# A change to a kernel

A Trainium2 kernel in raw Bass. Each change is traced through the code before it is run; then its result is given, and at the end why.

## The inputs

From the reference program:

~~~python
kernel_name = 'mk_gnn_preln_d4_gnn_r8_7b6047'
~~~

The reference program's inputs, by name, type and shape:

~~~text
x: float32 [6250, 128]
src: int32 [200000]
dst: int32 [200000]
edge_attr_20: float32 [200000, 20]
edge_type_64: int32 [200000]
edge_weight1: float32 [200000, 1]
L0_gnn_W1: float32 [128, 128]
L0_gnn_b1: float32 [128]
L0_gnn_W2: float32 [128, 128]
L0_gnn_b2: float32 [128]
L1_gnn_W_in: float32 [128, 128]
L1_gnn_W_f1: float32 [20, 128]
L1_gnn_b_f1: float32 [128]
L1_gnn_W_f2: float32 [128, 128]
L1_gnn_b_f2: float32 [128]
L1_gnn_W_o1: float32 [128, 128]
L1_gnn_b_o1: float32 [128]
L1_gnn_W_o2: float32 [128, 128]
L1_gnn_b_o2: float32 [128]
L2_gnn_Wl: float32 [128, 128]
L2_gnn_bl: float32 [128]
L2_gnn_Wr: float32 [128, 128]
L2_gnn_br: float32 [128]
L2_gnn_We: float32 [1, 128]
L2_gnn_att: float32 [128]
L2_gnn_bias_out: float32 [128]
L2_gnn_bn_gamma: float32 [128]
L2_gnn_bn_beta: float32 [128]
L3_gnn_rel_embed_weight: float32 [64, 128]
L3_gnn_W: float32 [128, 128]
~~~

## The kernel

This version passes the check below. Parts that the changes do not touch are left out, as marked.

~~~python
from contextlib import ExitStack
import concourse.bass as bass
from concourse import mybir
F32 = mybir.dt.float32
BF16 = mybir.dt.bfloat16
I32 = mybir.dt.int32
ALU = mybir.AluOpType
ACT = mybir.ActivationFunctionType
AX = mybir.AxisListType.X
P = 128
NODES = 6250
D = 128
# ... lines 13 to 19 left out
KG = 4
GE = KG * P
U = 4
NG = (EDGES // GE + 1 + WIN + U - 1) // U * U
# ... lines 24 to 29 left out
RW = 4
# ... lines 31 to 39 left out
NL = NG + 5 * U
# ... lines 41 to 51 left out
        self.counts = {}
# ... lines 53 to 60 left out
def program(nc, x, src, dst, attr, etype, weight, W1, b1, W2, b2, W_in, W_f1, b_f1, W_f2, b_f2,
# ... lines 62 to 64 left out
    def sb(stack, name, shape, dt=F32):
        return stack.enter_context(nc.sbuf_tensor(name, shape, dt))
# ... lines 67 to 72 left out
    with top:
# ... lines 74 to 88 left out
        iota_b = sb(top, "iota_b", [P, P], BF16)
        iota_f, half_less = sb(top, "iota_f", [P, P]), sb(top, "half_less", [P, WP + 1])
        ident = sb(top, "ident", [P, P])
        ident_b = sb(top, "ident_b", [P, P], BF16)
        own_b, far_b = sb(top, "own_b", [P, P], BF16), sb(top, "far_b", [P, P], BF16)
        before = sb(top, "before", [P, P])
        ones = sb(top, "ones", [P, P])
        ones_b = sb(top, "ones_b", [P, P], BF16)
        store = sb(top, "list_store", [P, 14 * NL])
# ... lines 98 to 114 left out
        rel2 = sb(top, "rel2", [P, 2 * D], BF16)
        part_id = sb(top, "part_id", [P, 2])
# ... lines 117 to 124 left out
        k.nc, k.since, k.link, k.chain, k.linked, k.sem, k.sb, k.pb = nc, since, link, chain, linked, sem, sb, pb
# ... lines 126 to 128 left out
        k.iota_b, k.iota_f, k.half_less, k.ident, k.ident_b, k.own_b, k.far_b = iota_b, iota_f, half_less, ident, ident_b, own_b, far_b
        k.pair_lists, k.pair_bases, k.softs, k.wrows, k.gtable = pair_lists, pair_bases, softs, wrows, gtable
        k.before, k.ones, k.ones_b, k.glist, k.gbase = before, ones, ones_b, glist, gbase
        k.gsame = gsame
        k.plan, k.pbase, k.pfresh, k.store = plan, pbase, pfresh, store
# ... lines 134 to 136 left out
        k.rel, k.W_f1, k.b_f1 = rel, W_f1, b_f1
        k.weights, k.rows, k.wide, k.w_f1, k.bf1, k.rel2, k.part_id = weights, rows, wide, w_f1, bf1, rel2, part_id
        k.bf2 = bf2
        k.banks = pb(top, "banks", [P, 8, 512])
        k.psum = [k.banks[:, i, :] for i in range(8)]
# ... lines 142 to 148 left out
        k.near = sb(top, "near", [P, WP, 3 * D], BF16)
# ... lines 150 to 197 left out
def pack_edges(k, kept):
    nc, link, sb = k.nc, k.link, k.sb
# ... lines 200 to 203 left out
    xs, hs, acc, near = k.xs, k.hs, k.acc, k.near
# ... lines 205 to 471 left out
        earlier, owned, attr_out, wt_back, wt_free = sem("earlier"), sem("owned"), sem("attr_out"), sem("wt_back"), sem("wt_free")
# ... lines 473 to 577 left out
        sb = lambda name, shape, dt=F32: k.sb(own, "lists_" + name, shape, dt)
# ... lines 579 to 668 left out
        sb = lambda name, shape: k.sb(own, "sum_" + name, shape)
# ... lines 670 to 853 left out
def fresh_rows(k, near_W, near_bias=None, table_W=None, table_bias=None, rows=None):
# ... lines 855 to 859 left out
    with ExitStack() as own:
        sb = lambda name, shape, dt=F32: k.sb(own, f"{near_W}_{name}", shape, dt)
# ... lines 862 to 865 left out
        turn_ps, near_ps, table_ps = k.psum[0:2], k.psum[2:4], k.psum[4:6]
        spread = lambda b, n: wide[b][:, :].unsqueeze(1).to_broadcast([P, n, D])
# ... lines 868 to 986 left out
def clear(k):
    sems = [*k.stage.values(), *k.rows_in]
# ... lines 989 to 995 left out
class Counts:
    def __init__(self, eng):
        self.eng, self.kept = eng, {}
    def turn(self):
        self.kept = {}
# ... lines 1001 to 1008 left out
        self.sems = [k.stage[name] for name in leads]
# ... lines 1010 to 1012 left out
    def start(self, eng, *sems):
        for sem in sems:
            eng.sem_inc(sem, CREDIT - self.lead[sem.name])
    def wait(self, eng, now, sem, g, a, behind=0):
        eng.wait_ge(sem, now(g, a - behind + 1 + CREDIT - self.lead[sem.name]))
# ... lines 1018 to 1042 left out
def skewed(eng, *stages, counts=None, turn=U, total=NG, exact=False, first=None):
    most = max(lead for lead, _ in stages)
    for n in range(-most, 0):
        for lead, stage in stages:
            if n + lead >= 0:
                stage(0, n + lead)
    if first:
        first()
    whole = (total - 2 * turn) // turn * turn if exact else total
    with eng.Fori(0, whole, turn) as g:
        if counts:
            counts.turn()
        for u in range(turn):
            for lead, stage in stages:
                stage(g, u + lead)
    for n in range(whole, total):
        for lead, stage in stages:
            if n + lead < total:
                stage(0, n + lead)
# ... lines 1062 to 1090 left out
def sum_targets(k):
    nc = k.nc
    LOAD, SENT, FREE = 10, 3, 0
    FETCH, HOT, SUM, ADD = 6, 2, 1, 0
    TAKE, ATTR, HIDDEN, POSITIVE, SOFT, STORE = 10, 7, 6, 5, 1, 0
    S, H = 2 * U, U
    stages = Stages(k, dict(rel_ready=HOT, onehot_ready=HOT, summed=SUM, added=ADD, kept=ADD, attr_turned=ATTR, attrT_ready=ATTR,
# ... lines 1098 to 1102 left out
    wait, start = stages.wait, stages.start
    loads_in, gathered = k.loads_in, k.gathered
    s_load, s_gather = [k.since(x) for x in loads_in], [k.since(x) for x in gathered]
    with ExitStack() as own:
        sb = lambda name, shape, dt=F32: k.sb(own, "t_" + name, shape, dt)
# ... lines 1108 to 1114 left out
        rows, ends, rel = sb("rows", [P, S, KG, RW]), sb("ends", [P, S, KG, RW]), sb("rel", [P, H, KG])
# ... lines 1116 to 1133 left out
        def slot_count(now, g, a, each, base=0):
# ... lines 1135 to 1138 left out
        with nc.Block() as block:
# ... lines 1140 to 1265 left out
            def _(act):
# ... lines 1267 to 1277 left out
                def keep(g, a):
# ... lines 1279 to 1283 left out
                    nc.scalar.activation(k.acc[:, w, 0:D], cur[:, a % U, :].unsqueeze(1), ACT.Copy).then_inc(kept, 1)
# ... lines 1285 to 1293 left out
                def turn_attr(g, a):
# ... lines 1295 to 1298 left out
                    nc.scalar.activation(attr_t[:, a % 2, :], attr_ps[a % 2], ACT.Copy).then_inc(attrT_ready, 1)
                def sizes(g, a):
# ... lines 1301 to 1310 left out
                    if a % U == U - 1:
                        four = slice(u - U + 1, u + 1)
                        wait(act, now, size_ready, g, a)
                        nc.scalar.activation(size[:, four, :], size[:, four, :], ACT.Exp, scale=-1.0).then_inc(exps_ready, U)
                def store(g, a):
# ... lines 1316 to 1327 left out
            def _(pe):
# ... lines 1329 to 1334 left out
                def total(g, a):
# ... lines 1336 to 1339 left out
                    wait(pe, now, added, g, a, 2)
# ... lines 1341 to 1345 left out
                    last.then_inc(summed, 1)
# ... lines 1347 to 1366 left out
def sum_messages(k):
    nc, o = k.nc, 1
    LOAD, HOT, SUM, ADD = 6, 2, 1, 0
    S, H = 2 * U, U
    stages = Stages(k, dict(onehot_ready=HOT, summed=SUM, added=ADD, kept=ADD))
    onehot_ready, summed, added, kept = stages.sems
    wait, start = stages.wait, stages.start
    loads_in, by_pool = k.loads_in, k.gathered
    s_load, s_pool = [k.since(x) for x in loads_in], [k.since(x) for x in by_pool]
    with ExitStack() as own:
        rows, hot = k.sb(own, "m_rows", [P, S, KG, MW]), k.sb(own, "m_hot", [P, H, KG, P])
        cur = k.sb(own, "m_cur", [P, U, D])
        spread = [P, KG, P]
        with nc.Block() as block:
            @block.sync
            def _(sp):
                now = Counts(sp)
                def load(g, a):
                    if a % 2 == 0:
                        wait(sp, now, summed, g, a, S)
# ... lines 1387 to 1393 left out
            def _(pool):
                now = Counts(pool)
                def load(g, a):
                    if a % 2:
                        wait(pool, now, summed, g, a, S)
# ... lines 1399 to 1406 left out
            def _(dve):
# ... lines 1408 to 1411 left out
                def one_hot(g, a):
# ... lines 1413 to 1415 left out
                    wait(dve, now, summed, g, a, H)
# ... lines 1417 to 1420 left out
                def add(g, a):
                    u = a % U
                    wait(dve, now, summed, g, a)
                    wait(dve, now, added, g, a, 1)
                    wait(dve, now, kept, g, a, U)
                    nc.vector.scalar_tensor_tensor(cur[:, u, :], cur[:, (u - 1) % U, :], k.gsame[:, bass.ds(g + a, 1)],
                                                   k.psum[a % 2][:, 0:D], ALU.mult, ALU.add).then_inc(added, 1)
                skewed(dve, (HOT, one_hot), (ADD, add), counts=now, turn=S)
            @block.scalar
            def _(act):
                now = Counts(act)
                start(act, kept)
                def keep(g, a):
                    wait(act, now, added, g, a)
                    act.sem_inc(k.loading, 1)
                    wait(act, now, kept, g, a, 1)
                    act.sem_inc(k.loading, 1)
                    w = window(act, k, o, g + a)
                    nc.scalar.activation(k.acc[:, w, 0:D], cur[:, a % U, :].unsqueeze(1), ACT.Copy).then_inc(kept, 1)
                skewed(act, (ADD, keep), counts=now, turn=S)
            @block.tensor
            def _(pe):
                now = Counts(pe)
                start(pe, summed)
                def total(g, a):
                    u = a % S
                    wait(pe, now, onehot_ready, g, a)
                    wait(pe, now, added, g, a, 2)
# ... lines 1449 to 1451 left out
                    last.then_inc(summed, 1)
# ... lines 1453 to 1455 left out
def filter_messages(k):
    nc = k.nc
    HOT, TURN, FILTER, MESSAGE = 5, 4, 1, 0
    LOAD, SENT, FREE, S = 7, 3, 0, 2 * U
    stages = Stages(k, dict(rel_ready=HOT, onehot_ready=HOT, onehot_turned=TURN, onehotT_ready=TURN, far_ready=FILTER, filter_ready=FILTER,
                            carried=MESSAGE, message_ready=MESSAGE + 1))
    rel_ready, onehot_ready, onehot_turned, onehotT_ready, far_ready, filter_ready, carried, message_ready = stages.sems
    wait, start = stages.wait, stages.start
# ... lines 1464 to 1467 left out
    with ExitStack() as own:
        sb = lambda name, shape, dt=F32: k.sb(own, "f_" + name, shape, dt)
        base, group, same = k.pbase[0], sb("group", [P, NL]), sb("same", [P, NL])
        rows, pos = sb("rows", [P, S, KG, RW]), sb("pos", [P, S, KG], I32)
        rel, hot, hot_t = sb("rel", [P, S, KG]), sb("hot", [P, U, KG, P], BF16), sb("hot_t", [P, U, GE], BF16)
# ... lines 1473 to 1477 left out
        hot_ps, far_ps, filter_ps = k.psum[0].bitcast(BF16)[:, 0:GE], k.psum[4:6], k.psum[6:8]
# ... lines 1479 to 1483 left out
        def slot_count(now, g, a, each, base=0):
            return now(g, base + each * (a // S + 1), each // S)
        with nc.Block() as block:
            @block.sync
            def _(sp):
                now = Counts(sp)
                sp.dma_start(group[:, :], k.pair_bases[0, 1:2, :].broadcast_to([P, NL])).then_inc(planned, 16)
# ... lines 1491 to 1529 left out
            def _(dve):
# ... lines 1531 to 1548 left out
                def one_hot(g, a):
# ... lines 1550 to 1554 left out
                    wait(dve, now, onehot_turned, g, a, U)
# ... lines 1556 to 1558 left out
                def message(g, a):
# ... lines 1560 to 1572 left out
                    for q in range(KG):
                        span = slice(q * D, (q + 1) * D)
# ... lines 1575 to 1587 left out
            def _(act):
# ... lines 1589 to 1600 left out
                def turn(g, a):
                    wait(act, now, onehot_turned, g, a)
                    nc.scalar.activation(hot_t[:, a % U, :], hot_ps, ACT.Copy).then_inc(onehotT_ready, 1)
# ... lines 1604 to 1617 left out
                act.dma_start(k.gbase[:, :], k.bases[1:2, :].broadcast_to([P, NL])).then_inc(list_in, 16)
                act.dma_start(k.plan[1][:, :, :], k.pair_lists[1:2, 0:3, :]).then_inc(list_in, 16)
                act.dma_start(k.pbase[1][:, :], k.pair_bases[1, 0:1, :].broadcast_to([P, NL])).then_inc(list_in, 16)
            @block.tensor
            def _(pe):
# ... lines 1623 to 1625 left out
                def turn(g, a):
                    wait(pe, now, onehot_ready, g, a)
                    wait(pe, now, onehotT_ready, g, a, 1)
                    for q in range(KG):
                        last = nc.tensor.transpose(hot_ps[:, q * P:(q + 1) * P], hot[:, a % U, q, :], k.ident_b[:, :])
                    last.then_inc(onehot_turned, 1)
                def filters(g, a):
# ... lines 1633 to 1635 left out
                    wait(pe, now, onehotT_ready, g, a)
                    for q in range(KG):
                        span = slice(q * P, (q + 1) * P)
# ... lines 1639 to 1652 left out
def near_rows(pe, k, o, g, ps, hot_t, ready, value, stop=True):
# ... lines 1654 to 1661 left out
def gat_edges(k):
    nc, o = k.nc, 0
    LOAD, HERE, WEIGHT, WEIGHED, SENT, FREE = 12, 10, 8, 7, 6, 0
    COLS, KEYS, HOT, NEAR, SCORE, JOIN, MAX, SUM, ADD = 8, 7, 6, 5, 4, 3, 2, 1, 0
    S, H, R = 2 * U, 2 * U, 4 * U
    stages = Stages(k, dict(cols_ready=COLS, keys_spread=KEYS, keys_taken=KEYS, onehotT_ready=HOT, near_ready=NEAR,
                            in1=SCORE, scores=SCORE, joined=JOIN, rested=JOIN, parted=JOIN, parts_turned=JOIN, parts_taken=JOIN,
                            spread=MAX, group_max=MAX, exp_in=MAX,
                            carried=MAX, weighed=MAX, shrink=MAX, prob_turned=MAX, prob_ready=SUM, summed=SUM, added=ADD, kept=ADD))
    (cols_ready, keys_spread, keys_taken, onehotT_ready, near_ready, in1, scores, joined, rested, parted, parts_turned, parts_taken,
     spread, group_max, exp_in, carried, weighed, shrink, prob_turned, prob_ready, summed, added, kept) = stages.sems
    wait, start = stages.wait, stages.start
# ... lines 1674 to 1677 left out
    with ExitStack() as own:
        sb = lambda name, shape, dt=F32: k.sb(own, "a_" + name, shape, dt)
        rows, rel = sb("rows", [P, R, KG, RW]), sb("rel", [P, S, KG])
        weight = sb("weight", [P, S, GE], BF16)
        keys, hot_t = sb("keys", [P, 2, GE], BF16), sb("hot_t", [P, H, GE], BF16)
# ... lines 1683 to 1690 left out
        gmax, before, bounded, factor = sb("gmax", [P, 1]), sb("before", [P, U]), sb("bounded", [P, U]), sb("factor", [P, U])
        cur = k.staging[:, 0:U * XW].rearrange("p (u c) -> p u c", u=U)
        prob = sb("prob", [P, 2, GE])
        loads_in, gathered = k.loads_in, k.gathered
        near_ps, spread_ps, prob_ps, key_ps, sum_ps = k.psum[0:2], k.psum[2:4], k.psum[4], k.psum[5], k.psum[6:8]
# ... lines 1696 to 1700 left out
        def slot_count(now, g, a, each, base=0):
# ... lines 1702 to 1704 left out
        with nc.Block() as block:
            @block.sync
            def _(sp):
# ... lines 1708 to 1728 left out
                def free(g, a):
                    sp.wait_ge(summed, pairs_until(sp, k, o, g + a))
# ... lines 1731 to 1747 left out
            def _(dve):
# ... lines 1749 to 1769 left out
                def columns(g, a):
# ... lines 1771 to 1773 left out
                    nc.vector.tensor_scalar(rel[:, a % S, :], flat(row), base[:, bass.ds(g + a, 1)], None, ALU.subtract)\
                        .then_inc(cols_ready, 1)
                def one_hots(g, a):
                    wait(dve, now, keys_taken, g, a)
                    wait(dve, now, spread, g, a, H)
                    nc.vector.tensor_scalar(hot_t[:, a % H, :], keys[:, a % 2, :], k.part_id[:, 0:1], None, ALU.is_equal)\
                        .then_inc(onehotT_ready, 1)
                def meet(g, a):
# ... lines 1782 to 1787 left out
                    wait(dve, now, near_ready, g, a)
                    met = near_ps[b].rearrange("p (q d) -> p q d", d=D)
                    nc.vector.tensor_tensor(met, met, far[:, slot, :, 0:D].rearrange("p a q d -> p (a q) d"), ALU.add).then_inc(in1, 1)
                def score_edges(g, a):
                    b = a % 2
                    wait(dve, now, in1, g, a)
                    for q in range(KG):
                        last = nc.vector.scalar_tensor_tensor(work[:, q, :], near_ps[b][:, q * D:(q + 1) * D], 0.0, att8[:, :], ALU.max,
                                                              ALU.mult, accum_out=raw[:, b, q:q + 1])
                    last.then_inc(scores, 1)
                def join(g, a):
                    b = a % 2
                    wait(dve, now, scores, g, a)
# ... lines 1801 to 1810 left out
                def node_max(g, a):
                    u, b, f = a % U, a % 2, bass.ds(g + a, 1)
                    past = cur[:, (u - 1) % U, D + 1:D + 2]
                    wait(dve, now, exp_in, g, a, 1)
                    wait(dve, now, kept, g, a, U)
                    nc.vector.tensor_scalar(bounded[:, u:u + 1], past, fresh[:, f], -LOW, ALU.add, ALU.min)
                    wait(dve, now, spread, g, a)
                    nc.vector.tensor_reduce(gmax[:, :], spread_ps[b], AX, ALU.max).then_inc(group_max, 1)
                    wait(dve, now, group_max, g, a)
                    nc.vector.scalar_tensor_tensor(cur[:, u, D + 1:D + 2], gmax[:, :], -1.0, bounded[:, u:u + 1], ALU.mult, ALU.min)\
                        .then_inc(exp_in, 1)
                def add(g, a):
                    u, b = a % U, a % 2
                    wait(dve, now, summed, g, a)
                    wait(dve, now, shrink, g, a)
                    wait(dve, now, added, g, a, 1)
                    nc.vector.scalar_tensor_tensor(cur[:, u, 0:D + 1], cur[:, (u - 1) % U, 0:D + 1], factor[:, u:u + 1],
                                                   sum_ps[b][:, 0:D + 1], ALU.mult, ALU.add).then_inc(added, 1)
                skewed(dve, (JOIN, join), (SCORE, meet), (JOIN, rest), (HOT, one_hots), (JOIN, last_rest), (MAX, node_max),
                       (ADD, add), (COLS, columns), (SCORE, score_edges), counts=now, turn=S)
            @block.scalar
            def _(act):
                now = Counts(act)
                start(act, keys_taken, parts_taken, carried, weighed, shrink, prob_ready, kept)
                def take_prob(g, a):
                    b = a % 2
                    wait(act, now, prob_turned, g, a)
                    wait(act, now, summed, g, a, 2)
                    nc.scalar.activation(prob[:, b, :], prob_ps, ACT.Copy).then_inc(prob_ready, 1)
                def take_parts(g, a):
                    b = a % 2
                    wait(act, now, parts_turned, g, a)
                    wait(act, now, spread, g, a, 2)
                    nc.scalar.activation(parts_t[0:3 * KG, b, :], parts_ps[b], ACT.Copy).then_inc(parts_taken, 1)
                def carry(g, a):
                    u = a % U
                    wait(act, now, exp_in, g, a, 1)
                    wait(act, now, shrink, g, a, U)
                    nc.scalar.activation(before[:, u:u + 1], cur[:, (u - 1) % U, D + 1:D + 2], ACT.Identity,
                                         bias=fresh[:, bass.ds(g + a, 1)]).then_inc(carried, 1)
                def take_keys(g, a):
                    wait(act, now, keys_spread, g, a)
                    wait(act, now, onehotT_ready, g, a, 2)
                    nc.scalar.activation(keys[:, a % 2, :], key_ps, ACT.Copy).then_inc(keys_taken, 1)
                def weigh(g, a):
                    u, b = a % U, a % 2
                    wait(act, now, exp_in, g, a)
                    nc.scalar.activation(prob_t[:, b, :], spread_ps[b], ACT.Exp, bias=cur[:, u, D + 1:D + 2]).then_inc(weighed, 1)
                    wait(act, now, added, g, a, U)
                    wait(act, now, carried, g, a)
                    nc.scalar.activation(factor[:, u:u + 1], before[:, u:u + 1], ACT.Exp, scale=-1.0,
                                         bias=cur[:, u, D + 1:D + 2]).then_inc(shrink, 1)
                def keep(g, a):
                    wait(act, now, added, g, a)
                    act.sem_inc(k.loading, 1)
                    wait(act, now, kept, g, a, 1)
                    act.sem_inc(k.loading, 1)
                    w = pair_window(act, k, o, g + a)
                    nc.scalar.activation(k.acc[:, w, 0:D + 2], cur[:, a % U, 0:D + 2].unsqueeze(1), ACT.Copy).then_inc(kept, 1)
                skewed(act, (SUM, take_prob), (MAX, carry), (KEYS, take_keys), (MAX, weigh), (JOIN, take_parts), (ADD, keep),
                       counts=now, turn=S)
            @block.tensor
            def _(pe):
                now = Counts(pe)
                start(pe, keys_spread, near_ready, parts_turned, spread, prob_turned, summed)
                def spread_keys(g, a):
                    u = a % S
                    wait(pe, now, cols_ready, g, a)
                    wait(pe, now, keys_taken, g, a, 1)
                    for q in range(KG):
                        last = nc.tensor.matmul(key_ps[:, q * P:(q + 1) * P], top_half(rel[:, u, q:q + 1]), k.ident_b[:, :],
                                                start=True, stop=True)
                    last.then_inc(keys_spread, 1)
                def rows_near(g, a):
                    b, h = a % 2, a % H
# ... lines 1886 to 1889 left out
                    wait(pe, now, scores, g, a, 2)
                    wait(pe, now, onehotT_ready, g, a)
                    for q in range(KG):
                        span = near_ps[b][:, q * D:(q + 1) * D]
                        for i in range(3):
                            nc.tensor.matmul(span, hot_t[:, h, q * P:(q + 1) * P], flat(k.near[:, w, i * D:(i + 1) * D]), start=i == 0, stop=False)
                        last = nc.tensor.matmul(span, flat(weight[:, slot, q:GE:KG]), term[:, :], start=False, stop=True)
                    last.then_inc(near_ready, 1)
                def turn_parts(g, a):
# ... lines 1899 to 1901 left out
                    columns = score[:, b, :, :].rearrange("p i q -> p (i q)").bitcast(BF16)[:, 1:6 * KG:2]
                    nc.tensor.matmul(parts_ps[b], columns, k.ident_b[:, :], start=True, stop=True).then_inc(parts_turned, 1)
                def spreads(g, a):
                    b = a % 2
                    nc.tensor.matmul(spread_ps[b], k.far_b[:, :], k.ones_b[:, 0:1].to_broadcast([P, GE]), start=True, stop=False,
                                     skip_group_check=True)
                    nc.tensor.matmul(spread_ps[b], k.own_b[:, :], hot_t[:, a % H, :], start=False, stop=False, skip_group_check=True)
# ... lines 1909 to 1912 left out
                    last.then_inc(spread, 1)
                def turn_prob(g, a):
                    b = a % 2
                    wait(pe, now, weighed, g, a)
                    for q in range(KG):
                        last = nc.tensor.transpose(prob_ps[:, q * P:(q + 1) * P], prob_t[:, b, q * P:(q + 1) * P], k.ident[:, :])
                    last.then_inc(prob_turned, 1)
                def sums(g, a):
                    b = a % 2
                    slot = bass.ds(slot_of(pair_group(pe, k, o, g + a)), 1)
                    wait(pe, now, prob_ready, g, a)
                    wait(pe, now, added, g, a, 2)
                    for q in range(KG):
                        last = nc.tensor.matmul(sum_ps[b][:, 0:D + 1], prob[:, b, q * P:(q + 1) * P], flat(far[:, slot, q, 0:D + 1]),
                                                start=q == 0, stop=q == KG - 1)
                    last.then_inc(summed, 1)
                skewed(pe, (MAX, spreads), (SUM, sums), (KEYS, spread_keys), (NEAR, rows_near), (JOIN, turn_parts), (MAX, turn_prob),
                       counts=now, turn=S)
    for u in range(S):
        k.since.passed(16 * len(range(u, NGA, S)), loads_in[u])
        k.since.passed(16 * KG * len(range(u, NGA, S)), gathered[u])
def relation(k):
# ... lines 1935 to 1946 stand in the diff
    XW = D + 4
    with ExitStack() as own:
# ... lines 1949 to 1962 stand in the diff
        def slot_count(now, g, a, each, base=0):
            return now(g, base + each * (a // S + 1), each // S)
        def rows_count(now, g, a):
            return now(g, 16 * (a // U + 1), 16 // U)
        with nc.Block() as block:
            @block.sync
            def _(sp):
                now = Counts(sp)
                sp.sem_inc(rows_free, S)
                def load(g, a):
                    sp.dma_start(rows[:, a % R, :, :],
                                 k.mrec[bass.ds((g + a) * GE, GE), M_SRC:MW].bitcast(I32).rearrange("(p q) c -> p q c", q=KG))\
                        .then_inc(k.rows_in[a % U], 16)
                def here(g, a):
                    sp.wait_ge(k.rows_in[a % U], rows_count(now, g, a))
# ... lines 1978 to 1981 left out
                def free(g, a):
                    sp.wait_ge(summed, pairs_until(sp, k, o, g + a))
                    sp.sem_inc(rows_free, 1)
                skewed(sp, (FREE, free), (LOAD, load), (HERE, here), (SENT, send), counts=now, turn=R, total=NGA, exact=True)
            @block.gpsimd
            def _(pool):
                now = Counts(pool)
                def gather(g, a):
                    u = a % S
                    pool.wait_ge(k.rows_in[a % U], rows_count(now, g, a))
                    pool.wait_ge(rows_free, now(g, a + 1))
                    pool.sem_inc(k.begun, 1)
                    for q in range(KG):
                        pool.indirect_dma_start(
                            far[:, u, q, 0:D], None, k.table[:, :],
                            bass.IndirectOffsetOnAxis(ap=rows[:, a % R, q, M_DST - M_SRC:M_DST - M_SRC + 1], axis=0))\
                            .then_inc(gathered[u], 16)
                skewed(pool, (SENT, gather), counts=now, turn=R, total=NGA, exact=True)
            @block.vector
            def _(dve):
                now = Counts(dve)
# ... lines 2003 to 2009 stand in the diff
                    dve.wait_ge(records_in, in_order(group))
                    row = lambda c: flat(rows[:, bass.ds(slot_of(group, R), 1), :, c - M_SRC])
                    nc.vector.tensor_scalar(rel[:, u, :], row(M_SRC), base[:, f], None, ALU.subtract)
                    nc.vector.tensor_copy(kind[:, u, :], row(M_TYPE)).then_inc(cols_ready, 1)
                    nc.vector.tensor_scalar(hide[:, u, :], row(M_BASE), base[:, f], -BIG, ALU.not_equal, ALU.mult)
# ... lines 2015 to 2023 stand in the diff
                    group = pair_group(dve, k, o, g + a)
                    slot = bass.ds(slot_of(group), 1)
                    dve.wait_ge(rows_here, in_order(group))
                    wait(dve, now, edge_term, g, a)
                    wait(dve, now, scores, g, a, 1)
                    for q in range(KG):
                        last = nc.vector.scalar_tensor_tensor(
                            work[:, q, :], near_ps[b][:, q * D:(q + 1) * D], 1.0, flat(far[:, slot, q, 0:D]), ALU.mult, ALU.mult,
                            accum_out=raw[:, q:q + 1])
                    last.then_inc(edge_dot, 1)
                    wait(dve, now, edge_dot, g, a)
                    wait(dve, now, weighed, g, a, S)
                    nc.vector.tensor_tensor(score[:, u, :], raw[:, :], hide[:, u, :], ALU.add).then_inc(masked, 1)
                    wait(dve, now, masked, g, a)
                    wait(dve, now, spread, g, a, S)
                    nc.vector.tensor_reduce(peak[:, u:u + 1], score[:, u, :], AX, ALU.max).then_inc(scores, 1)
                def running_max(g, a):
                    u, f = a % S, bass.ds(g + a, 1)
                    past = cur[:, (u - 1) % S, D + 1:D + 2]
                    wait(dve, now, exp_in, g, a, 1)
                    wait(dve, now, shrink, g, a, S)
                    nc.vector.tensor_scalar(before[:, u:u + 1], past, fresh[:, f], None, ALU.add)
                    wait(dve, now, spread, g, a)
                    nc.vector.tensor_reduce(gmax[:, :], peak_ps[a % 2][:, 0:P], AX, ALU.max).then_inc(group_max, 1)
                    wait(dve, now, kept, g, a, S)
# ... lines 2049 to 2062 stand in the diff
                    wait(dve, now, shrink, g, a)
# ... lines 2064 to 2075 stand in the diff
                    nc.scalar.activation(keys[:, a % 2, :, :], key_ps, ACT.Copy).then_inc(keys_taken, 1)
                def terms(g, a):
                    b = a % 2
                    wait(act, now, near_ready, g, a)
                    nc.scalar.activation(near_ps[b], near_ps[b], ACT.Tanh).then_inc(edge_term, 1)
                def exps(g, a):
                    u = a % S
                    wait(act, now, exp_in, g, a)
                    wait(act, now, prob_ready, g, a, S)
                    nc.scalar.activation(prob[:, u, :], score[:, u, :], ACT.Exp, bias=cur[:, u, D + 1:D + 2]).then_inc(weighed, 1)
# ... lines 2086 to 2091 stand in the diff
                    wait(act, now, kept, g, a, 1)
# ... lines 2093 to 2103 stand in the diff
                    wait(pe, now, keys_taken, g, a, 1)
                    for i, col in enumerate((rel, kind)):
                        for q in range(KG):
                            last = nc.tensor.matmul(key_ps[:, i, q * P:(q + 1) * P], top_half(col[:, u, q:q + 1]), k.ident_b[:, :],
                                                    start=True, stop=True)
                    last.then_inc(keys_spread, 1)
                def near(g, a):
                    h, b = a % H, a % 2
                    w = pair_window(pe, k, o, g + a)
                    wait(pe, now, onehotT_ready, g, a)
                    wait(pe, now, scores, g, a, 2)
                    for q in range(KG):
                        span = slice(q * P, (q + 1) * P)
# ... lines 2117 to 2126 stand in the diff
                    wait(pe, now, group_max, g, a, 2)
                    nc.tensor.matmul(peak_ps[a % 2][:, 0:P], peak[:, u:u + 1].to_broadcast([P, P]), k.ident[:, :],
                                     start=True, stop=True).then_inc(spread, 1)
                def sums(g, a):
                    b = a % 2
                    slot = bass.ds(slot_of(pair_group(pe, k, o, g + a)), 1)
                    wait(pe, now, prob_ready, g, a)
                    wait(pe, now, added, g, a, 2)
                    for q in range(KG):
# ... lines 2136 to 2142 stand in the diff
    staged, based, bent, multiplied, shifted, sized, lifted, rooted, freed, renewed, high = (k.node[x] for x in names)
    s, a, h, m, f, z, l, q, e, r, g0 = (k.since(k.node[x]) for x in names)
    NB = len(BLOCKS)
    bias, gamma, beta = (k.wide[n][0] for n in ("bias_out", "bn_g", "bn_b"))
    all_banks = k.banks[:, :, :].rearrange("p b c -> p (b c)")
    sum_ps, square_ps = all_banks[:, 0:5 * D], all_banks[:, 1024:1024 + 5 * D]
    at = lambda ps, i: ps[:, 0:4 * D] if i < NB - 1 else ps[:, 4 * D:5 * D]
    wide = lambda t, n: t[:, :].unsqueeze(1).to_broadcast([P, n, D])
    assert BLOCKS[-1][1] == 1 and all(n == 4 for _, n in BLOCKS[:-1])
    with ExitStack() as own:
        mean, scale, square = k.sb(own, "bn_mean", [P, D]), k.sb(own, "bn_scale", [P, D]), k.sb(own, "bn_square", [P, 2, 4 * D])
        over = k.stat[0]
        with nc.Block() as block:
            @block.vector
            def _(dve):
                k.link(dve, nc.vector.tensor_scalar(over[:, :], acc[:, 0:WIN, D], 1e-16, None, ALU.add))
# ... lines 2159 to 2171 left out
                k.link(dve, nc.vector.tensor_reduce(mean[:, :], sum_ps.rearrange("p (v d) -> p d v", d=D), AX, ALU.add))
# ... lines 2173 to 2179 left out
                k.link(dve, nc.vector.tensor_reduce(scale[:, :], square_ps.rearrange("p (v d) -> p d v", d=D), AX, ALU.add))
                nc.vector.tensor_scalar(scale[:, :], scale[:, :], 1.0 / NODES, 1e-5, ALU.mult, ALU.add).then_inc(rooted, 1)
                dve.wait_ge(rooted, q + 2)
                k.link(dve, nc.vector.reciprocal(scale[:, :], scale[:, :]))
                k.link(dve, nc.vector.tensor_tensor(scale[:, :], scale[:, :], gamma[:, :], ALU.mult))
                dve.wait_ge(freed, e + NB)
                for step in range(NB + 2):
                    if step < NB:
                        w, n = BLOCKS[step]
                        nc.vector.tensor_tensor(hs[:, w:w + n, :], hs[:, w:w + n, :], wide(scale, n), ALU.mult).then_inc(high, 1)
# ... lines 2190 to 2201 left out
            def _(act):
                for i in range(NB):
# ... lines 2204 to 2208 left out
                    else:
                        last.then_inc(sized, 1)
                        act.wait_ge(sized, z + 1)
                        nc.scalar.activation(hs[:, w, :], hs[:, w, :], ACT.Copy, scale=k.valid[:, :]).then_inc(bent, 1)
                for i in range(NB):
# ... lines 2214 to 2216 left out
                    nc.scalar.activation(by_window(square[:, i % 2, :], n), hs[:, w:w + n, :], ACT.Square,
                                         scale=1.0 if i < NB - 1 else k.valid[:, :]).then_inc(sized, 1)
                act.wait_ge(rooted, q + 1)
                nc.scalar.activation(scale[:, :], scale[:, :], ACT.Sqrt).then_inc(rooted, 1)
            @block.tensor
            def _(pe):
                for i in range(NB):
                    w, n = BLOCKS[i]
                    pe.wait_ge(bent, h + i + 1)
                    nc.tensor.matmul(at(sum_ps, i), k.ones[:, :], hs[:, w:w + n, :].rearrange("p w d -> p (w d)"),
# ... lines 2227 to 2240 left out
def plain_rows(k):
# ... lines 2242 to 2245 left out
    with ExitStack() as own:
        mean2, gap, var, root, shift = (k.sb(own, "plain_" + n, [P, WIN]) for n in ("mean2", "gap", "var", "root", "shift"))
        rest = k.sb(own, "plain_rest", [P, 2, 4 * D])
        with nc.Block() as block:
# ... lines 2250 to 2258 left out
            def _(dve):
# ... lines 2260 to 2268 left out
                for i in range(NB):
                    w, n = BLOCKS[i]
                    hi, mid, lo = (k.near[:, w:w + n, p * D:(p + 1) * D] for p in range(3))
# ... lines 2272 to 2277 left out
            def _(act):
# ... lines 2279 to 2281 left out
                for i in range(NB):
                    w, n = BLOCKS[i]
                    for v in range(w, w + n):
                        last = nc.scalar.activation(hs[:, v, :], xs[:, v, :], ACT.Relu, bias=shift[:, v:v + 1], scale=root[:, v:v + 1])
                    last.then_inc(normed, 1)
            @block.gpsimd
            def _(pool):
                for i in range(NB):
                    w, n = BLOCKS[i]
                    pool.wait_ge(normed, n0 + i + 1)
                    nc.gpsimd.tensor_copy(k.near[:, w:w + n, 0:D], hs[:, w:w + n, :]).then_inc(high, 1)
# ... lines 2293 to 2295 left out
def relation_nodes(k):
# ... lines 2297 to 2301 left out
    with ExitStack() as own:
# ... lines 2303 to 2305 left out
        with nc.Block() as block:
            @block.vector
            def _(dve):
                nc.vector.tensor_reduce(col[:, :], acc[:, 0:WIN, D + 1], AX, ALU.min).then_inc(rooted, 1)
                dve.wait_ge(based, a + 1)
                nc.vector.tensor_reduce(row[:, :], k.psum[0][0:1, 0:P], AX, ALU.min).then_inc(rooted, 1)
# ... lines 2312 to 2337 left out
            def _(act):
                act.wait_ge(rooted, q + 3)
                nc.scalar.activation(stat[0][:, :], stat[0][:, :], ACT.Exp).then_inc(rooted, 1)
                for step in range(NB + 1):
                    if step < NB:
# ... lines 2343 to 2345 left out
                        nc.scalar.activation(turn_sb[:, step % 2, 0:n], turn_ps[step % 2][:, 0:n], ACT.Copy).then_inc(turned_sb, 1)
                    i = step - 1
                    if i >= 0:
# ... lines 2349 to 2351 left out
                        nc.scalar.activation(low[:, i % 2, 0:n], out_ps[i % 2][:, 0:n], ACT.Copy, scale=0.2).then_inc(bent, 1)
            @block.tensor
            def _(pe):
                pe.wait_ge(rooted, q + 1)
                nc.tensor.transpose(k.psum[0][0:1, 0:P], col[:, :], k.ident[:, :]).then_inc(based, 1)
                pe.wait_ge(rooted, q + 2)
                nc.tensor.matmul(k.psum[1][:, 0:1], k.ones[0:1, :], row[:, :], start=True, stop=True).then_inc(based, 1)
# ... lines 2359 to 2408 left out
~~~

## The check

Each version is built for the chip and then run in the instruction-level simulator with its race detector on. The run must end, and the outputs must be finite and agree with the reference within bounds. A version can fail by a data race, a semaphore race, a deadlock, NaN or inf, wrong values, a read of memory that it has not written, or a refusal by the build. The simulator fills memory that was never written with NaN and refuses most reads of bytes that still belong to an earlier tile.

## Change 1, to the kernel above

~~~diff
--- before.py
+++ after.py
@@ -1935,12 +1935,12 @@
     nc, o = k.nc, 1
     LOAD, HERE, SENT, FREE = 12, 10, 5, 0
     COLS, KEYS, HOT, NEAR, SCORE, MAX, WEIGH, ADD = 7, 6, 5, 4, 3, 2, 1, 0
-    S, H, R = 2 * U, 4, 4 * U
+    S, H, R = 2 * U, 2 * U, 4 * U
     stages = Stages(k, dict(cols_ready=COLS, keys_spread=KEYS, keys_taken=KEYS, onehotT_ready=HOT, near_ready=NEAR, edge_term=NEAR, edge_dot=SCORE, masked=SCORE, scores=SCORE,
-                            spread=MAX, group_max=MAX, exp_in=MAX, weighed=MAX, shrink=MAX, prob_ready=WEIGH, summed=WEIGH,
+                            onehot_turned=MAX, spread=MAX, group_max=MAX, exp_in=MAX, weighed=MAX, shrink=MAX, prob_ready=WEIGH, summed=WEIGH,
                             added=ADD, kept=ADD))
-    (cols_ready, keys_spread, keys_taken, onehotT_ready, near_ready, edge_term, edge_dot, masked, scores, spread, group_max, exp_in,
-     weighed, shrink, prob_ready, summed, added, kept) = stages.sems
+    (cols_ready, keys_spread, keys_taken, onehotT_ready, near_ready, edge_term, edge_dot, masked, scores, onehot_turned, spread, group_max,
+     exp_in, weighed, shrink, prob_ready, summed, added, kept) = stages.sems
     wait, start = stages.wait, stages.start
     records_in, rows_here, rows_free = (k.stage[n] for n in ("records_in", "rows_here", "rows_free"))
     base, fresh = k.pbase[o], k.pfresh[o]
@@ -1949,14 +1949,15 @@
         sb = lambda name, shape, dt=F32: k.sb(own, "r_" + name, shape, dt)
         rows, keys = sb("rows", [P, R, KG, MW - M_SRC], I32), sb("keys", [P, 2, 2, GE], BF16)
         rel, hide, kind = sb("rel", [P, S, KG]), sb("hide", [P, S, KG]), sb("kind", [P, S, KG])
-        hot_t, kind_t = sb("hot_t", [P, H, GE], BF16), sb("kind_t", [P, H, GE], BF16)
+        hot_t, kind_t = sb("hot_t", [P, H, GE], BF16), sb("kind_t", [P, U, GE], BF16)
         far = sb("far", [P, S, KG, XW])
         work, raw, score, peak = sb("work", [P, KG, D]), sb("raw", [P, KG]), sb("score", [P, S, KG]), sb("peak", [P, S])
         gmax, before, factor = sb("gmax", [P, 1]), sb("before", [P, S]), sb("factor", [P, S])
-        prob, share = sb("prob", [P, S, KG]), sb("share", [P, 2, KG, P])
+        prob, share = sb("prob", [P, S, KG]), k.store[:, 10 * NL:10 * NL + 2 * GE].rearrange("p (b q c) -> p b q c", b=2, q=KG)
         cur = sb("cur", [P, S, XW])
         loads_in, gathered = k.loads_in, k.gathered
         near_ps, sum_ps, peak_ps, key_ps = k.psum[0:2], k.psum[2:4], k.psum[4:6], k.banks[:, 6:8, :]
+        hot_ps = [ps[:, 2 * P:4 * P].bitcast(BF16) for ps in peak_ps]
         top_half = lambda col: col.bitcast(BF16)[:, 1:2].to_broadcast([P, P])
         flat = lambda t: t.rearrange("p a c -> p (a c)")
         s_load, s_gather = [k.since(x) for x in loads_in], [k.since(x) for x in gathered]
@@ -2003,7 +2004,7 @@
                 k.link(dve, nc.vector.memset(cur[:, :, :], 0.0))
                 k.link(dve, nc.vector.memset(cur[:, :, D + 1:D + 2], -LOW))
                 k.link(dve, nc.vector.memset(far[:, :, :, D:XW], 1.0))
-                start(dve, cols_ready, onehotT_ready, edge_dot, masked, scores, group_max, exp_in, prob_ready, added)
+                start(dve, cols_ready, onehotT_ready, edge_dot, masked, scores, group_max, exp_in, added)
                 def columns(g, a):
                     u, f = a % S, bass.ds(g + a, 1)
                     group = pair_group(dve, k, o, g + a)
@@ -2015,9 +2016,10 @@
                 def one_hots(g, a):
                     h, b = a % H, a % 2
                     wait(dve, now, keys_taken, g, a)
-                    wait(dve, now, near_ready, g, a, H)
+                    wait(dve, now, onehot_turned, g, a, H)
+                    wait(dve, now, near_ready, g, a, U)
                     nc.vector.tensor_scalar(hot_t[:, h, :], keys[:, b, 0, :], k.part_id[:, 0:1], None, ALU.is_equal)
-                    nc.vector.tensor_scalar(kind_t[:, h, :], keys[:, b, 1, :], k.part_id[:, 1:2], None, ALU.is_equal)\
+                    nc.vector.tensor_scalar(kind_t[:, a % U, :], keys[:, b, 1, :], k.part_id[:, 1:2], None, ALU.is_equal)\
                         .then_inc(onehotT_ready, 1)
                 def score_edges(g, a):
                     u, b = a % S, a % 2
@@ -2049,14 +2051,6 @@
                     wait(dve, now, group_max, g, a)
                     nc.vector.scalar_tensor_tensor(cur[:, u, D + 1:D + 2], gmax[:, :], -1.0, past, ALU.mult, ALU.min)\
                         .then_inc(exp_in, 1)
-                def weigh(g, a):
-                    u, b = a % S, a % 2
-                    wait(dve, now, weighed, g, a)
-                    wait(dve, now, summed, g, a, 2)
-                    for q in range(KG):
-                        last = nc.vector.tensor_scalar(share[:, b, q, :], k.iota_b[:, :], rel[:, u, q:q + 1],
-                                                       prob[:, u, q:q + 1], ALU.is_equal, ALU.mult)
-                    last.then_inc(prob_ready, 1)
                 def add(g, a):
                     u, b = a % S, a % 2
                     wait(dve, now, summed, g, a)
@@ -2064,12 +2058,12 @@
                     wait(dve, now, added, g, a, 1)
                     nc.vector.scalar_tensor_tensor(cur[:, u, 0:D + 1], cur[:, (u - 1) % S, 0:D + 1], factor[:, u:u + 1],
                                                    sum_ps[b][:, 0:D + 1], ALU.mult, ALU.add).then_inc(added, 1)
-                skewed(dve, (HOT, one_hots), (ADD, add), (WEIGH, weigh), (SCORE, score_edges), (MAX, running_max), (COLS, columns),
+                skewed(dve, (HOT, one_hots), (ADD, add), (SCORE, score_edges), (MAX, running_max), (COLS, columns),
                        counts=now, turn=S)
             @block.scalar
             def _(act):
                 now = Counts(act)
-                start(act, keys_taken, edge_term, weighed, shrink, kept)
+                start(act, keys_taken, edge_term, weighed, shrink, prob_ready, kept)
                 def take_keys(g, a):
                     wait(act, now, keys_spread, g, a)
                     wait(act, now, onehotT_ready, g, a, 2)
@@ -2086,6 +2080,14 @@
                     wait(act, now, added, g, a, S)
                     nc.scalar.activation(factor[:, u:u + 1], before[:, u:u + 1], ACT.Exp, scale=-1.0,
                                          bias=cur[:, u, D + 1:D + 2]).then_inc(shrink, 1)
+                def share_out(g, a):
+                    u, b = a % S, a % 2
+                    wait(act, now, weighed, g, a)
+                    wait(act, now, onehot_turned, g, a)
+                    wait(act, now, summed, g, a, 2)
+                    for q in range(KG):
+                        last = nc.scalar.activation(share[:, b, q, :], hot_ps[b][:, q * P:(q + 1) * P], ACT.Copy, scale=prob[:, u, q:q + 1])
+                    last.then_inc(prob_ready, 1)
                 def keep(g, a):
                     wait(act, now, added, g, a)
                     act.sem_inc(k.loading, 1)
@@ -2093,11 +2095,11 @@
                     act.sem_inc(k.loading, 1)
                     w = pair_window(act, k, o, g + a)
                     nc.scalar.activation(k.acc[:, w, 0:D + 2], cur[:, a % S, 0:D + 2].unsqueeze(1), ACT.Copy).then_inc(kept, 1)
-                skewed(act, (KEYS, take_keys), (NEAR, terms), (MAX, exps), (ADD, keep), counts=now, turn=S)
+                skewed(act, (WEIGH, share_out), (KEYS, take_keys), (NEAR, terms), (MAX, exps), (ADD, keep), counts=now, turn=S)
             @block.tensor
             def _(pe):
                 now = Counts(pe)
-                start(pe, keys_spread, near_ready, spread, summed)
+                start(pe, keys_spread, near_ready, onehot_turned, spread, summed)
                 def spread_keys(g, a):
                     u = a % S
                     wait(pe, now, cols_ready, g, a)
@@ -2117,10 +2119,16 @@
                         for part in range(3):
                             nc.tensor.matmul(near_ps[b][:, span], hot_t[:, h, span], k.near[:, w, part * D:(part + 1) * D]
                                              .rearrange("p a d -> p (a d)"), start=part == 0, stop=False)
-                        nc.tensor.matmul(near_ps[b][:, span], kind_t[:, h, span], k.rel2[:, 0:D], start=False, stop=False)
-                        last = nc.tensor.matmul(near_ps[b][:, span], kind_t[:, h, span], k.rel2[:, D:2 * D],
+                        nc.tensor.matmul(near_ps[b][:, span], kind_t[:, a % U, span], k.rel2[:, 0:D], start=False, stop=False)
+                        last = nc.tensor.matmul(near_ps[b][:, span], kind_t[:, a % U, span], k.rel2[:, D:2 * D],
                                                 start=False, stop=True)
                     last.then_inc(near_ready, 1)
+                def turn_hot(g, a):
+                    h, b = a % H, a % 2
+                    wait(pe, now, prob_ready, g, a, 2)
+                    for q in range(KG):
+                        last = nc.tensor.transpose(hot_ps[b][:, q * P:(q + 1) * P], hot_t[:, h, q * P:(q + 1) * P], k.ident_b[:, :])
+                    last.then_inc(onehot_turned, 1)
                 def spreads(g, a):
                     u = a % S
                     wait(pe, now, scores, g, a)
@@ -2136,7 +2144,7 @@
                         last = nc.tensor.matmul(sum_ps[b][:, 0:D + 1], share[:, b, q, :], flat(far[:, slot, q, 0:D + 1]),
                                                 start=q == 0, stop=q == KG - 1)
                     last.then_inc(summed, 1)
-                skewed(pe, (MAX, spreads), (KEYS, spread_keys), (NEAR, near), (WEIGH, sums), counts=now, turn=S)
+                skewed(pe, (MAX, spreads), (MAX, turn_hot), (KEYS, spread_keys), (NEAR, near), (WEIGH, sums), counts=now, turn=S)
 def normalize_nodes(k):
     nc, xs, hs, acc = k.nc, k.xs, k.hs, k.acc
     names = ("staged", "based", "bent", "multiplied", "shifted", "sized", "lifted", "rooted", "freed", "renewed", "high")
~~~

### Trace

1. The hunks in order.
- Header: `H` goes from 4 to `2 * U` = 8. `onehot_turned` joins the stage table at lead MAX = 2.
- Buffers: `hot_t` takes 8 slots, `kind_t` stays at 4, `share` moves into `k.store` from column `10 * NL`, and `hot_ps[b]` is the upper half of bank 4+b.
- Vector: `prob_ready` leaves `start`, `one_hots` gains a wait and a changed distance, and `weigh` goes.
- Scalar: `prob_ready` joins `start`, and `share_out` is added first in the skew.
- Tensor: `onehot_turned` joins `start`, `near` indexes `kind_t` by `a % U`, and `turn_hot` is added after `spreads`.

2. Space. `hot_t` grows by 4 x 512 x 2 = 4096 bytes per partition. The removed `share` was 2 x 4 x 128 x 4 = 4096 bytes. The private total does not change.

3. Does `share` fit in the store and own its bytes? It needs 1024 fp32 columns from 10NL, and the store ends at 14NL, so NL must be at least 256. EDGES and WIN are in left-out lines, as is the carving of the store. Whether `gbase`, `gsame` or `glist` lie there and are dead by this phase cannot be shown. No finding rests on it.

4. Shapes. `ps[:, 256:512]` is 256 fp32 words, 1024 bytes, and becomes 512 bf16 columns, which equals GE. Each transpose takes a 128x128 bf16 block and writes bf16 into an even, 4-byte-aligned run. The Trainium skill's PSUM page says such a run lands at its own addresses. Scalar reads bf16 from PSUM, which is legal, and writes fp32 to SBUF with a `[P,1]` fp32 scale.

5. Is the value the same? Before: `share[e, q, n] = (iota[n] == rel[e,q]) * prob[e,q]`. Now `hot_t[n, q*P+e] = (rel[e,q] == n)`. Its transpose gives [e, n], scaled by `prob[e, q]` per partition. The one-hot is exact in bf16. The result agrees.

6. Slots of `hot_t`. For a = 13 the slot is 5, last used by a = 5. `wait(dve, now, onehot_turned, g, a, H)` asks for turn 5, which follows near(5) on the Tensor queue. `kind_t` slot 13 % 4 = 1 was used by near(9), and `near_ready` at distance 4 = U asks for exactly that. Is `hot_t` ready for turn_hot(a)? near(a) ran two trips earlier on the same engine behind `onehotT_ready(a)`. Both directions are ordered.

7. Removed block. `weigh` waited on `weighed(a)` and `summed(a-2)`. `share_out` has both, plus `onehot_turned(a)`. The `rel` slot was read by `weigh` and by `spread_keys`. Now only `spread_keys` reads it. columns(n+7) rewrites the slot of n-1, and the Vector engine has already taken `keys_taken(n+5)` in one_hots of the same trip, so the old matmuls are done. `prob` slot reuse in exps still waits `prob_ready` at distance S.

8. Semaphore credit. Each of the two changed names is started by the engine that increments it: `start(pe, ... onehot_turned ...)` and `start(act, ... prob_ready ...)`. Prologue trips add lead counts, consistent with `CREDIT - lead`. There is one incrementing engine each.

9. Deadlock. In trip n Tensor runs spreads(n+2), turn_hot(n+2), spread_keys(n+6), near(n+4), sums(n+1). Scalar runs share_out(n+1), take_keys(n+6), terms(n+4), exps(n+2), keep(n). share_out(n+1) needs weighed(n+1) and onehot_turned(n+1) from trip n-1 and summed(n-1) from trip n-2. sums(n+1) needs prob_ready(n+1), the first Scalar item of trip n. turn_hot(n+2) needs prob_ready(n), made in trip n-1. Vector's running_max(n+2) needs spread(n+2) of trip n, which precedes everything blocked. No cycle appears; the first trips, n = -7 onward, skip negative indices and keep the same order.

10. Bank 4+b now has two tenants: peak columns 0:128 and the turned one-hots in columns 256:512. Does spreads(a) collide with Scalar reading hot_ps of a-2? Before spreads(a), trip a-3 of Tensor ran sums(a-2), which waited `prob_ready(a-2)`, so that reading has ended. This side is ordered by sums.

11. Does share_out(a) read bank 4+b while Vector reduces peak(a)? share_out waits weighed(a), which follows exp_in(a), which follows group_max(a). Ordered. Peak(a+2) is written only after sums(a), so that neighbour is clear too.

12. Does turn_hot(a) write bank 4+b while Vector reads peak(a)? Take a = 10, b = 0, bank 4. spreads(10) writes `peak_ps[0][:, 0:P]` and increments `spread`. Vector waits for it and issues `tensor_reduce(gmax[:, :], peak_ps[a % 2][:, 0:P], ...)`, with `group_max` on completion. Tensor's next item is turn_hot(10): `wait(pe, now, prob_ready, g, a, 2)` asks for prob_ready(8). That belongs to an earlier group and is met independently of group_max(10). The four transposes then write `hot_ps[0]`, also bank 4, all 128 partitions. The next `group_max` wait on Tensor is for 9, in spreads(11), and group 10's comes in spreads(12). Neither precedes the transposes. Nothing orders the write against the read.

13. Do disjoint columns rescue it? The skill's PSUM page says a Tensor write and a Vector read in one bank and quadrant collide even with disjoint columns, and that guarding must go by bank. The overlap is likely, since both start right after the spread matmul. A late Vector engine does not help either.

14. `has_written`: the bf16 transposes clear the bank's bits, but the peak matmul is a single `start=True, stop=True` group, so nothing accumulates across them.

15. Weighing. Values, slots, credits and progress hold on the printed lines; the store region is unseen. The fault met first is the unordered pair in step 12, from the first group on. The forecast is a data race as a PSUM bank conflict between turn_hot's transposes and running_max's reduce. The remaining doubt is whether the detector judges by bank or by bytes, since the bytes are disjoint.

Verdict before the run: it fails with a data race (chance of passing: 33 in 100).

### Result

The version failed with a data race.

~~~text
PsumBankConflict: PSUM bank conflict (core 0): DVE READ(banks) and the earlier PE WRITE(banks) both use PSUM bank 4, partitions 0-31, and nothing orders them: the earlier instruction is PE instruction #34597 and engine DVE is only synchronized with PE instructions through #34593.
Prior Instruction I-27594 :  PE Matmult out=[dt.bfloat16@banks_set+4992:[[8192, 128], [1, 128]]] in=[dt.bfloat16@ident_b_set:[[128, 128], [1, 128]], dt.bfloat16@r_hot_t_set+384:[[4096, 128], [1, 128]]] start_tensor_calc=True stop_tensor_calc=True is_transpose=True tile_size=(128, 128) tile_position=(0, 0)  update:S[onehot_turned]++1
Current Instruction I-25966 : DVE TensorReduce wait:S[spread]>=15 out=[dt.float32@r_gmax_set:[[1, 128], [1, 1]]] in=[dt.float32@banks_set+2048:[[4096, 128], [1, 128]]] op=AluOpType.max axis=AxisListType.X  update:S[group_max]++1
~~~

## Trying a fix

Step 12 of the trace found this. The PE write at banks+4992 is `hot_ps[0]`, q = 3, in bank 4; the DVE read at +2048 is `peak_ps[0]`. DVE knows PE only through #34593, before transpose #34597. `turn_hot` has to wait for the same group's `group_max`.

~~~diff
--- before.py
+++ after.py
@@ -2126,4 +2126,5 @@
                 def turn_hot(g, a):
                     h, b = a % H, a % 2
+                    wait(pe, now, group_max, g, a)
                     wait(pe, now, prob_ready, g, a, 2)
                     for q in range(KG):
~~~

The reduce increments `group_max` on completion, so the transposes now follow it. In trip n Tensor waits for running_max(n+2), whose printed inputs come from spreads(n+2) or earlier trips, so no cycle appears. Vector increments the semaphore in order, and the count uses its existing credit. The `prob_ready` wait still orders the Scalar reads. The unseen remainder is the region of `k.store` that `share` takes; it could hide a second fault. Chance of passing: 83 in 100.

The patched version passed the check.

The run confirms the cure on the simulator; the patched version was not run on a chip. The wait orders the transposes after the same group's reduce, the pair the message names. It gives up their overlap, and Tensor's later items in the trip wait behind it too. The distance-2 `group_max` wait in `spreads` becomes redundant. Calling `turn_hot` after `near` with this wait would hold up fewer items; untried.

## Why change 1 failed

The rule is in the message and in the Trainium skill's PSUM page: guard by bank and quadrant, even at disjoint columns. Before the change banks 4 and 5 held only peaks in this phase, and `group_max` at distance 2 in `spreads` kept each new peak matmul behind the last reduce of that bank. By that page, an overlap on a chip raises `PSUM_COLLISION` and can corrupt the read; not run.

The trace in hindsight. The forecast was right, and step 12 decided it. Step 1 is loose in saying that `one_hots` gains a changed distance: `H` was 4 and `U` is 4, so the distance of the `near_ready` wait stays 4, as step 6 uses it. Step 3 left open who owns the store from column `10 * NL`, since those lines are not printed. The patched version keeps `share` there and passes, which settles that doubt for the simulator's check. The doubt in step 15, whether the detector judges by bank or by bytes, is settled: the two accesses touch different columns and it still objects. The trace named no second fault, and the run showed none.

To carry over. When a change puts a second buffer into the unused columns of a PSUM bank, list every engine that touches the bank and check that waits, directly or through a chain, order each pair of accesses from two different engines in the same 32-partition quadrant, including the new Tensor write against the Vector read of the older buffer in the same group.
